# A change to a kernel

A Trainium2 kernel in Tile for eight cores. Each change is traced through the code before it is run; then its result is given, and at the end why.

## The inputs

From the reference program:

~~~python
kernel_name = 'mk_adj_resnorm_d2_adj_r2_7364a3'
~~~

The reference program's inputs, by name, type and shape, before any split over the cores:

~~~text
x: bfloat16 [16, 512, 512]
adj: bfloat16 [16, 512, 512]
L0_gnn_Wq: bfloat16 [512, 512]
L0_gnn_Wk: bfloat16 [512, 512]
L0_gnn_Wv: bfloat16 [512, 512]
L0_gnn_Wo: bfloat16 [512, 512]
L1_gnn_router_w: bfloat16 [512, 4]
L1_gnn_router_b: bfloat16 [4]
L1_gnn_expert_w: bfloat16 [4, 512, 512]
L1_gnn_bn_gamma: bfloat16 [4, 512]
L1_gnn_bn_beta: bfloat16 [4, 512]
~~~

## The kernel

This version passes the check below.

~~~python
import concourse.bass as bass
import concourse.replica_groups as rg
from concourse import mybir
from concourse.libnrt import PhysicalAddress
from concourse.masks import make_identity
AF = mybir.ActivationFunctionType
ALU = mybir.AluOpType
AX = mybir.AxisListType
F32 = mybir.dt.float32
BF = mybir.dt.bfloat16
U32 = mybir.dt.uint32
ENG = mybir.EngineType
NB = 2
D = 512
C = 4
H = 16
SCALE = 512 ** -0.5
EPS = 1e-5
ALL = ("core_a", "core_b", "hbm")
def input_shard_spec():
    return {"x": (ALL, None, None), "adj": (ALL, None, None)}
def _phys(logical):
    return PhysicalAddress.from_phys(rg.logical_to_physical_core_id(logical, 0))
def _mask(a, b):
    return rg.get_dma_mask_from_physical(a.phys, b.phys)
def kernel(tc, ins, outs):
    nc = tc.nc
    out = outs[0]
    x, adj = ins["x"], ins["adj"]
    PS = bass.MemoryType.PSUM
    from contextlib import ExitStack
    with ExitStack() as st:
        const = st.enter_context(tc.tile_pool(name="const", bufs=1))
        big = st.enter_context(tc.tile_pool(name="big", bufs=1))
        work = st.enter_context(tc.tile_pool(name="work", bufs=6))
        small = st.enter_context(tc.tile_pool(name="small", bufs=8))
        psum = st.enter_context(tc.tile_pool(name="psum", bufs=1, space=PS))
        n_ps = [0, 0, 0, 0]
        def at(bank_, shape, dt=F32):
            n_ps[0] += 1
            return psum.tile(shape, dt, name=f"ps{n_ps[0]}", offset=2048 * bank_)
        def slotS(shape):
            n_ps[1] += 1
            return at(2 * ((n_ps[1] - 1) % 3), shape)
        def mm(shape, dt=F32):
            n_ps[2] += 1
            return at(6 + (n_ps[2] - 1) % 2, shape, dt)
        def nat(ap):
            return ap.rearrange("(c p) d -> p c d", p=128)
        xn = [big.tile([128, C, D], BF, name=f"xn{b}") for b in range(NB)]
        WT = {k: const.tile([128, C, D], BF, name=f"WT_{k}") for k in "qkvo"}
        xT = [big.tile([128, C, D], BF, name=f"xT{b}", tag=f"xT{b}") for b in range(NB)]
        aT = [big.tile([128, C, D], BF, name=f"aT{b}") for b in range(NB)]
        Wd = {k: ins["L0_gnn_W" + k] for k in "qkvo"}
        W0 = {k: const.tile([128, D], BF, name=f"W0_{k}") for k in "qk"}
        for k in "qk":
            nc.sync.dma_start(out=W0[k][:], in_=Wd[k][0:128, :])
        nc.scalar.preload_act_table_set("natural_log_exp_and_others")
        nc.sync.dma_start_transpose(out=xT[0][:], in_=x[0])
        nc.sync.dma_start_transpose(out=aT[0][:], in_=adj[0])
        nc.sync.dma_start_transpose(out=WT["v"][:], in_=Wd["v"][:, :])
        for k in "qk":
            nc.sync.dma_start_transpose(out=WT[k][:, :, 128:], in_=Wd[k][128:, :])
        nc.sync.dma_start_transpose(out=xT[1][:], in_=x[1])
        nc.sync.dma_start_transpose(out=aT[1][:], in_=adj[1])
        nc.sync.dma_start_transpose(out=WT["o"][:], in_=Wd["o"][:, :])
        for b in range(NB):
            nc.sync.dma_start(out=xn[b][:], in_=nat(x[b]))
        ident = const.tile([128, 128], BF, name="ident")
        make_identity(nc, ident[:])
        ones = const.tile([128, D], BF, name="ones")
        nc.vector.memset(ones[:], 1.0)
        rw = const.tile([128, C, 4], BF, name="rw")
        rb = const.tile([128, 4], BF, name="rb")
        gb = const.tile([8, D], BF, name="gb")
        nc.sync.dma_start(out=rw[:], in_=ins["L1_gnn_router_w"].rearrange("(c p) e -> p c e", p=128))
        nc.sync.dma_start(
            out=rb[:], in_=ins["L1_gnn_router_b"].rearrange("(o e) -> o e", o=1).broadcast_to([128, 4]))
        nc.sync.dma_start(out=gb[0:4, :], in_=ins["L1_gnn_bn_gamma"][:, :])
        nc.sync.dma_start(out=gb[4:8, :], in_=ins["L1_gnn_bn_beta"][:, :])
        Wx = big.tile([128, 4, C, D], BF, name="Wx")
        nc.sync.dma_start(out=Wx[:], in_=ins["L1_gnn_expert_w"].rearrange("e (c p) k -> p e c k", p=128))
        iota = const.tile([128, 4], F32, name="iota")
        for e in range(4):
            nc.vector.memset(iota[:, e:e + 1], float(e))
        gbT = const.tile([128, C, 8], F32, name="gbT")
        E = [big.tile([128, C, D], BF, name=f"E{b}", tag=f"E{b}") for b in range(NB)]
        QT = [big.tile([128, C, D], BF, name=f"QT{b}", tag=f"QT{b}") for b in range(NB)]
        KT = [big.tile([128, C, D], BF, name=f"KT{b}", tag=f"KT{b}") for b in range(NB)]
        V = [big.tile([128, C, H, 33], BF, name=f"V{b}") for b in range(NB)]
        on = [big.tile([128, C, D], BF, name=f"on{b}", tag=f"on{b}") for b in range(NB)]
        rall = [const.tile([128, C, C, 4], F32, name=f"rall{b}") for b in range(NB)]
        for b in range(NB):
            nc.gpsimd.memset(V[b][:, :, :, 32:33], 1.0)
        oT = [big.tile([128, C, D], BF, name=f"oT{b}") for b in range(NB)]
        x1 = [big.tile([128, C, D], BF, name=f"x1_{b}", tag=f"QT{b}") for b in range(NB)]
        YT = [big.tile([128, C, D], BF, name=f"YT{b}", tag=f"xT{b}") for b in range(NB)]
        gT = [big.tile([128, C, D], BF, name=f"gT{b}", tag=f"on{b}") for b in range(NB)]
        NST, NCH = 8, 8
        idx2 = const.tile([128, NB], F32, name="idx2")
        every_i = const.tile([128, 8, NB], F32, name="every_i")
        every = const.tile([128, 8, NB * NST], F32, name="every")
        stat = const.tile([128, NB, NST], F32, name="stat")
        nc.vector.memset(stat[:], 0.0)
        acc = const.tile([128, C, 2], F32, name="acc")
        junk = const.tile([128, D], BF, name="junk")
        rwf = const.tile([128, C, 4], F32, name="rwf")
        sc8 = [const.tile([128, 8], F32, name=f"sc8{b}") for b in range(NB)]
        mi = [const.tile([128, 8], U32, name=f"mi{b}") for b in range(NB)]
        xr = [const.tile([128, C + 1, 4], F32, name=f"xr{b}") for b in range(NB)]
        ones_f = const.tile([128, 128], F32, name="ones_f")
        nc.gpsimd.memset(ones_f[:], 1.0)
        for b in range(NB):
            nc.vector.memset(sc8[b][:], -3.0e38)
        gsel = [const.tile([128, 2, C], F32, name=f"gsel{b}") for b in range(NB)]
        oneh = [const.tile([128, 4], F32, name=f"oneh{b}") for b in range(NB)]
        eps = const.tile([128, 1], F32, name="eps")
        nc.vector.memset(eps[:], EPS)
        warm = at(5, [128, D])
        for _ in range(5):
            nc.tensor.matmul(warm[:], ones[:, 0:128], ones[:], start=True, stop=True)
        mhalf = const.tile([128, 1], F32, name="mhalf")
        nc.vector.memset(mhalf[:], -0.5)
        mode = ["S"]
        post = ["v"]
        def bank(shape, dt=F32):
            if mode[0] == "S":
                n_ps[3] += 1
                return at((n_ps[3] - 1) % 5, shape, dt)
            return mm(shape, dt)
        def copy(eng, out, in_):
            if eng == "a":
                nc.scalar.copy(out=out, in_=in_)
            else:
                nc.vector.tensor_copy(out=out, in_=in_)
        pending = []
        def flush():
            while pending:
                pending.pop(0)[1]()
        def run(fn, *a):
            name = fn.__name__
            b = next((v for v in a if isinstance(v, int)), None)
            reads, writes = {
                "p_V": ([], ["V", b]), "emit_PV": ([["V", b]], ["on", b]),
                "t_o": ([["on", b]], ["oT", b]), "oproj": ([["oT", b]], None),
                "y_mm": ([], ["YT", b]), "yw": ([["YT", b]], None)}.get(name, ([], None)) if a else ([], None)
            if any(w in reads for w, _ in pending):
                flush()
            after = fn(*a)
            flush()
            if after is not None:
                pending.append((writes, after))
        def now(fn, *a):
            run(fn, *a)
            flush()
        def router_w():
            nc.gpsimd.tensor_scalar(out=rwf[:], in0=rw[:], scalar1=1.0 / 512, scalar2=None, op0=ALU.mult)
            for b in range(NB):
                nc.gpsimd.tensor_scalar(out=xr[b][:, C, :], in0=rb[:], scalar1=1.0 / 128, scalar2=None, op0=ALU.mult)
        def e_adj(b, kc):
            nc.scalar.activation(E[b][:, kc, :], aT[b][:, kc, :], AF.Exp, scale=2.0)
        def p_T(dst, w, b, g, eng="v"):
            ps = bank([128, D])
            for kc in range(C):
                nc.tensor.matmul(ps[:], WT[w][:, kc, g * 128:(g + 1) * 128], xT[b][:, kc, :],
                                 start=kc == 0, stop=kc == C - 1)
            return lambda: copy(eng, dst[:, g, :], ps[:])
        def p_V(b, mc):
            ps = bank([128, D])
            for kc in range(C):
                nc.tensor.matmul(ps[:], xT[b][:, kc, mc * 128:(mc + 1) * 128], WT["v"][:, kc, :],
                                 start=kc == 0, stop=kc == C - 1)
            return lambda: copy("v", V[b][:, mc, :, 0:32], ps[:].rearrange("p (h d) -> p h d", d=32))
        cnt = [0]
        S_of, P_of = {}, {}
        def emit_S(u):
            b, g, mc = u
            S_of[u] = [slotS([128, 2, D]) for _ in range(2)]
            for j in range(4):
                nc.tensor.matmul(S_of[u][j // 2][:, j % 2, :], KT[b][32 * j:32 * j + 32, g, mc * 128:(mc + 1) * 128],
                                 QT[b][32 * j:32 * j + 32, g, :], start=True, stop=True, tile_position=(32 * j, 0))
        def emit_exp(u):
            P_of[u] = work.tile([128, C, D], BF, name="P", bufs=7)
            for hf in range(2):
                nc.scalar.activation(P_of[u][:, 2 * hf:2 * hf + 2, :], S_of[u][hf][:], AF.Exp, scale=SCALE)
            del S_of[u]
        def emit_mult(u, hf):
            b, g, mc = u
            np_ = 1 + (mc + 1) % 2
            for eng, j0, j1 in ([(nc.vector, 2, 4)] if hf else [(nc.gpsimd, 0, np_), (nc.vector, np_, 2)]):
                if j0 == j1:
                    continue
                ebc = E[b][:, mc, :].rearrange("p (o n) -> p o n", o=1).broadcast_to([128, j1 - j0, D])
                eng.tensor_tensor(out=P_of[u][:, j0:j1, :], in0=P_of[u][:, j0:j1, :], in1=ebc, op=ALU.mult)
        def emit_PV(b, g, np_):
            os_ps = mm([128, 2, 4, 33])
            for i in range(2):
                for j in range(4):
                    n0 = (2 * np_ + i) * 128
                    for mc in range(C):
                        nc.tensor.matmul(os_ps[:, i, j, :], P_of[(b, g, mc)][:, j, n0:n0 + 128],
                                         V[b][:, mc, 4 * g + j, :], start=mc == 0, stop=mc == C - 1)
            def after():
                r = rall[b][:, g, 2 * np_:2 * np_ + 2, :]
                nc.vector.reciprocal(out=r, in_=os_ps[:, :, :, 32])
                nc.vector.tensor_tensor(
                    out=on[b][:, 2 * np_:2 * np_ + 2, g * 128:(g + 1) * 128].rearrange("p c (h d) -> p c h d", d=32),
                    in0=os_ps[:, :, :, 0:32],
                    in1=r.rearrange("p c (h o) -> p c h o", o=1).broadcast_to([128, 2, 4, 32]), op=ALU.mult)
            return after
        def t_o(b, g):
            tp = bank([128, D], BF)
            for c in range(C):
                nc.tensor.transpose(tp[:, c * 128:(c + 1) * 128], on[b][:, c, g * 128:(g + 1) * 128], ident[:])
            return lambda: copy("v", oT[b][:, g, :], tp[:])
        def ln_bn(src):
            s6 = small.tile([128, 6], F32, name="s6")
            nc.vector.bn_stats(out=s6[:], in_=src)
            mv = small.tile([128, 2], F32, name="mv")
            nc.vector.bn_aggr(out=mv[:], in_=s6[:])
            return mv
        def ln_rs(mv):
            r = small.tile([128, 1], F32, name="rs")
            nc.scalar.activation(r[:], mv[:, 1:2], AF.Ln, bias=eps[:])
            nc.scalar.activation(r[:], r[:], AF.Exp, scale=-0.5)
            return mv, r
        def ln_rs_p(mv):
            v = small.tile([128, 1], F32, name="ve")
            nc.gpsimd.tensor_scalar(out=v[:], in0=mv[:, 1:2], scalar1=EPS, scalar2=None, op0=ALU.add)
            r = small.tile([128, 1], F32, name="rp")
            nc.gpsimd.tensor_tensor(out=r[:], in0=v[:], in1=mhalf[:], op=ALU.pow)
            return mv, r
        def neg_mean_p(mvr):
            nm = small.tile([128, 1], F32, name="nmp")
            nc.gpsimd.tensor_scalar(out=nm[:], in0=mvr[0][:, 0:1], scalar1=mvr[1][:], scalar2=-1.0, op0=ALU.mult,
                                    op1=ALU.mult)
            return nm
        def ln_apply(dst, src, mvr):
            mv, r = mvr
            nc.vector.tensor_scalar(out=dst, in0=src, scalar1=mv[:, 0:1], scalar2=r[:], op0=ALU.subtract,
                                    op1=ALU.mult)
        z_of = {}
        def oproj(b, c):
            ps = bank([128, D])
            direct = post[0] == "a"
            if direct:
                nc.tensor.matmul(ps[:], ident[:], xn[b][:, c, :], start=True, stop=False)
            for g in range(C):
                nc.tensor.matmul(ps[:], oT[b][:, g, c * 128:(c + 1) * 128], WT["o"][:, g, :],
                                 start=g == 0 and not direct, stop=g == C - 1)
            def after():
                if direct:
                    z_of[b, c] = ps, ln_bn(ps[:])
                else:
                    z = work.tile([128, D], BF, name="z", bufs=4)
                    nc.vector.tensor_tensor(out=z[:], in0=ps[:], in1=xn[b][:, c, :], op=ALU.add)
                    z_of[b, c] = z, ln_bn(z[:])
            return after
        def x1_rs(b, c):
            z, mv = z_of[b, c]
            z_of[b, c] = z, ln_rs(mv)
        def ln_apply_act(dst, src, mvr):
            mv, r = mvr
            nm = small.tile([128, 1], F32, name="nm")
            nc.vector.scalar_tensor_tensor(out=nm[:], in0=mv[:, 0:1], scalar=-1.0, in1=r[:], op0=ALU.mult,
                                           op1=ALU.mult)
            nc.scalar.activation(dst, src, AF.Identity, scale=r[:], bias=nm[:])
        def x1_apply(b, c):
            z, mvr = z_of.pop((b, c))
            (ln_apply_act if post[0] == "a" else ln_apply)(x1[b][:, c, :], z[:], mvr)
        xm_of, rv_of = {}, {}
        def xm_mm(b, c):
            if c == 0:
                xm_of[b] = mm([128, C])
            for kc in range(C):
                nc.tensor.matmul(xm_of[b][:, kc:kc + 1], x1[b][:, c, kc * 128:(kc + 1) * 128], ones[:, 0:1],
                                 start=c == 0 and kc == 0, stop=c == C - 1, skip_group_check=True)
        def xr_mult(b):
            nc.vector.tensor_tensor(
                out=xr[b][:, 0:C, :], in0=rwf[:],
                in1=xm_of[b][:].rearrange("p (c o) -> p c o", o=1).broadcast_to([128, C, 4]), op=ALU.mult)
        def r1(b):
            for c in range(C):
                xm_mm(b, c)
            return lambda: xr_mult(b)
        def r2(b):
            sc_ps = mm([128, C + 1, 4])
            nc.tensor.matmul(sc_ps[:].rearrange("p c e -> p (c e)"), ones_f[:],
                             xr[b][:].rearrange("p c e -> p (c e)"), start=True, stop=True)
            def after():
                nc.vector.tensor_reduce(out=sc8[b][:, 0:4], in_=sc_ps[:].rearrange("p c e -> p e c"), axis=AX.X,
                                        op=ALU.add)
                mx = small.tile([128, 8], F32, name="mx")
                nc.vector.max(out=mx[:], in_=sc8[b][:])
                nc.vector.max_index(out=mi[b][:], in_max=mx[:], in_values=sc8[b][:])
            return after
        def r3(b):
            idx = idx2[:, b:b + 1]
            nc.vector.tensor_copy(out=idx, in_=mi[b][:, 0:1])
            nc.vector.tensor_scalar(out=oneh[b][:], in0=iota[:], scalar1=idx, scalar2=None, op0=ALU.is_equal)
            ohb = oneh[b][:].rearrange("p (o e) -> p o e", o=1).broadcast_to([128, 2 * C, 4])
            ga = small.tile([128, 2 * C, 4], F32, name="ga")
            nc.vector.tensor_tensor(out=ga[:], in0=gbT[:].rearrange("p c (t e) -> p (c t) e", t=2), in1=ohb,
                                    op=ALU.mult)
            nc.vector.tensor_reduce(out=gsel[b][:].rearrange("p t c -> p c t"),
                                    in_=ga[:].rearrange("p (c t) e -> p c t e", t=2), axis=AX.X, op=ALU.add)
        def y_mm(b, kc):
            ps = bank([128, D])
            for c in range(C):
                nc.tensor.matmul(ps[:], x1[b][:, c, kc * 128:(kc + 1) * 128], aT[b][:, c, :],
                                 start=c == 0, stop=c == C - 1)
            return lambda: copy(post[0], YT[b][:, kc, :], ps[:])
        def yw(b, k):
            if k == 0:
                rv_of[b] = nc.tensor.value_load(mi[b][0:1, 0:1], min_val=0, max_val=3)
            ps = at((6, 7, 4, 5)[k], [128, D]) if b else bank([128, D])
            parts = ((0, 256), (256, 512)) if b and k == C - 1 else ((0, 512),)
            for n0, n1 in parts:
                for dc in range(C):
                    w = Wx[:, bass.ds(rv_of[b], 1), dc, k * 128:(k + 1) * 128].rearrange("p o k -> p (o k)")
                    nc.tensor.matmul(ps[:, n0:n1], w, YT[b][:, dc, n0:n1], start=dc == 0, stop=dc == C - 1)
            def after():
                if b == 0:
                    nc.scalar.activation(gT[b][:, k, :], ps[:], AF.Identity, accum_out=acc[:, k, 0:1])
                    return
                s6 = small.tile([128, 2, 6], F32, name="s62")[:, 0:len(parts), :]
                for i, (n0, n1) in enumerate(parts):
                    nc.vector.bn_stats(out=s6[:, i, :], in_=ps[:, n0:n1])
                mean, var = stat[:, b, 2 * k:2 * k + 1], stat[:, b, 2 * k + 1:2 * k + 2]
                nc.vector.bn_aggr(out=stat[:, b, 2 * k:2 * k + 2], in_=s6)
                nc.vector.scalar_tensor_tensor(out=var, in0=mean, scalar=mean, in1=var, op0=ALU.mult, op1=ALU.add)
                nc.scalar.copy(out=gT[b][:, k, :], in_=ps[:])
            return after
        def t_gb():
            tpg = bank([128, C, 8], BF)
            for kc in range(C):
                nc.tensor.transpose(tpg[:, kc, :], gb[:, kc * 128:(kc + 1) * 128], ident[0:8, 0:8])
            nc.vector.tensor_copy(out=gbT[:], in_=tpg[:])
        jobs, chain = [], []
        done_at = {}
        def job(due, cost, fn, *a):
            jobs.append((due, cost, fn, a))
        def link(name, cost, deps, fn, *a):
            chain.append((name, cost, deps, fn, a))
        def next_link(slot):
            for n, (name, cost, deps, fn, a) in enumerate(chain):
                if all(d in done_at and slot >= done_at[d] + gap for d, gap in deps):
                    del chain[n]
                    run(fn, *a)
                    done_at[name] = slot
                    return cost
            return None
        def pour(slot, budget):
            while budget > 0:
                cost = next_link(slot)
                if cost is None:
                    if not jobs:
                        break
                    _, cost, fn, a = jobs.pop(0)
                    run(fn, *a)
                budget -= cost
            return budget
        def pour_due(due):
            while any(d <= due for d, *_ in jobs):
                _, _, fn, a = jobs.pop(0)
                run(fn, *a)
        TC, MC = 0.35, 1.06
        QKV = {"q": QT, "k": KT}
        job(4, MC, p_V, 0, 0)
        for g in range(1, C):
            for i, k in enumerate("qk"):
                job(4 * g - 3 + i, MC, p_T, QKV[k][0], k, 0, g)
                if g == 1:
                    job(4, MC, p_V, 0, 1 + i)
            if g == 1:
                job(4, MC, p_V, 0, 3)
        for k in "qk":
            job(13, MC, p_T, QKV[k][1], k, 1, 0)
        for i in range(C):
            job(14 + i, 0, e_adj, 1, i)
            job(19, MC, p_V, 1, i)
        for g in range(1, C):
            for k in "qk":
                job(13 + 4 * g, MC, p_T, QKV[k][1], k, 1, g)
        job(20, 0.1, t_gb)
        job(20, 0, router_w)
        for c in range(C):
            link(f"o{c}", MC, [("t3", 1)] + ([(f"o{c - 1}", 2)] if c else []), oproj, 0, c)
            link(f"rs{c}", 0, [(f"o{c}", 1)], x1_rs, 0, c)
            link(f"ap{c}", 0, [(f"rs{c}", 1)], x1_apply, 0, c)
        link("r1", 0.6, [(f"ap{c}", 1) for c in range(C)], r1, 0)
        link("r2", 0.1, [("r1", 1)], r2, 0)
        for kc in range(C):
            link(f"y{kc}", MC, [("r1", 0)] if kc < 2 else [("post", 0)], y_mm, 0, kc)
        link("r3", 0, [("r2", 1)], r3, 0)
        chain.sort(key=lambda l: l[1])
        units = [(b, g, mc) for b in range(NB) for g in range(C) for mc in range(C)]
        with tc.manual_schedule(engines={ENG.PE, ENG.Activation, ENG.DVE, ENG.Pool}):
            for k in "qk":
                tw = mm([128, C, 128], BF)
                for kc in range(C):
                    nc.tensor.transpose(tw[:, kc, :], W0[k][:, kc * 128:(kc + 1) * 128], ident[:])
                copy("v", WT[k][:, :, 0:128], tw[:])
            for _ in range(3):
                nc.tensor.matmul(warm[:], ones[:, 0:128], ones[:], start=True, stop=True)
            now(p_T, QT[0], "q", 0, 0, "a")
            now(p_T, KT[0], "k", 0, 0, "v")
            mode[0] = "M"
            emit_S(units[0])
            emit_exp(units[0])
            e_adj(0, 0)
            pv = []
            credit = 0.0
            held = []
            for i, u in enumerate(units):
                b, g, mc = u
                pour_due(i)
                if i + 1 < len(units):
                    if i % 4 == 3:
                        flush()
                    emit_S(units[i + 1])
                    emit_exp(units[i + 1])
                    if i + 1 < C:
                        e_adj(0, i + 1)
                flush()
                emit_mult(u, 0)
                credit = min(credit, 0) + 1.55
                jobs[0:0] = [h for _, h in held if _ <= i]
                held = [(d, h) for d, h in held if d > i]
                if pv:
                    credit = pour(i, credit - 1.2) + 1.2
                    emit_mult(u, 1)
                    pb, pg, ph = pv.pop(0)
                    run(emit_PV, pb, pg, ph)
                    credit -= 0.8
                    if ph == 1:
                        if pb == 0 and pg < C - 1:
                            flush()
                            for c in range(C):
                                nc.sync.dma_start_transpose(out=oT[0][:, pg:pg + 1, c * 128:(c + 1) * 128],
                                                            in_=on[0][:, c, pg * 128:(pg + 1) * 128])
                        else:
                            if pb == 0:
                                done_at["t3"] = i + 1
                            held.append((i + (1 if pb == 0 else 2), (99, TC, t_o, (pb, pg))))
                    credit = pour(i, credit)
                else:
                    credit = pour(i, credit - 0.8) + 0.8
                    emit_mult(u, 1)
                    credit = pour(i, credit)
                if mc == C - 1:
                    pv += [(b, g, 0), (b, g, 1)]
            flush()
            for _, (_, _, fn, a) in held:
                run(fn, *a)
            assert not jobs, jobs
            b = 1
            mode[0], post[0] = "P", "a"
            assert n_ps[1] % 3 == 1
            zp = [at(2 + c, [128, D])[:] for c in range(C)]
            def z_part(c):
                nc.tensor.matmul(zp[c], ident[:], xn[b][:, c, :], start=True, stop=False)
                for g in range(C - 1):
                    nc.tensor.matmul(zp[c], oT[b][:, g, c * 128:(c + 1) * 128], WT["o"][:, g, :],
                                     start=False, stop=False)
            for c in range(2):
                z_part(c)
            while next_link(i + 1) is not None or any(l[0] == "r3" for l in chain):
                i += 1
            assert [l[0] for l in chain] == ["y2", "y3"], chain
            z_part(2)
            for p in pv:
                run(emit_PV, *p)
            flush()
            z_part(3)
            run(t_o, b, C - 1)
            run(y_mm, 0, 2)
            run(y_mm, 0, 3)
            for c in range(C):
                nc.tensor.matmul(zp[c], oT[b][:, C - 1, c * 128:(c + 1) * 128], WT["o"][:, C - 1, :],
                                 start=False, stop=True)
            now(yw, 0, 0)
            s6s, mvr = {}, {}
            def bn(c):
                s6s[c] = small.tile([128, 6], F32, name="s6")
                nc.vector.bn_stats(out=s6s[c][:], in_=zp[c])
            def aggr(c):
                mv = small.tile([128, 2], F32, name="mv")
                nc.vector.bn_aggr(out=mv[:], in_=s6s[c][:])
                mvr[c] = ln_rs_p(mv)
            def x1_act(c):
                nc.scalar.activation(x1[b][:, c, :], zp[c], AF.Identity, scale=mvr[c][1][:],
                                     bias=neg_mean_p(mvr[c])[:])
            bn(0)
            aggr(0)
            x1_act(0)
            bn(1)
            bn(2)
            aggr(1)
            bn(3)
            aggr(2)
            ln_apply(x1[b][:, 1, :], zp[1], mvr[1])
            aggr(3)
            now(yw, 0, 1)
            x1_act(2)
            ln_apply(x1[b][:, 3, :], zp[3], mvr[3])
            y4 = [at(kc, [128, D]) for kc in range(2)]
            def y1_mm(c, kcs):
                for kc in kcs:
                    nc.tensor.matmul(y4[kc][:], x1[b][:, c, kc * 128:(kc + 1) * 128], aT[b][:, c, :],
                                     start=c == 0, stop=c == C - 1)
            xm_mm(b, 0)
            y1_mm(0, (0, 1))
            now(yw, 0, 2)
            y4 += [at(kc, [128, D]) for kc in range(2, C)]
            y1_mm(0, (2, 3))
            for c in range(1, C):
                xm_mm(b, c)
                y1_mm(c, range(C))
            xr_mult(b)
            copy("a", YT[b][:, 0, :], y4[0][:])
            copy("v", YT[b][:, 1, :], y4[1][:])
            copy("a", YT[b][:, 2, :], y4[2][:])
            now(r2, b)
            copy("a", YT[b][:, 3, :], y4[3][:])
            now(yw, 0, 3)
            r3(b)
            for k in range(C):
                nc.scalar.activation(junk[:], gT[0][:, k, :], AF.Square, accum_out=acc[:, k, 1:2])
            nc.vector.tensor_scalar(out=stat[:, 0, 0:8], in0=acc[:].rearrange("p c t -> p (c t)"), scalar1=1.0 / 512,
                                    scalar2=None, op0=ALU.mult)
            nc.gpsimd.tensor_tensor(out=every_i[:, 0, 0:1], in0=rall[1][:, C - 1, C - 1, 3:4], in1=oneh[0][:, 0:1],
                                    op=ALU.mult)
            nc.gpsimd.tensor_copy(out=every[:, 0, 0:1], in_=every_i[:, 0, 0:1])
        def x1_pre(ps, i):
            for k in range(C):
                nc.tensor.matmul(ps[:, k * 128:(k + 1) * 128], ident[:], x1[i // C][:, i % C, k * 128:(k + 1) * 128],
                                 start=k == 0, stop=False, skip_group_check=True)
        groups = [list(range(8))]
        w = const.tile([128, NB, 16], F32, name="w")
        with tc.collective(replica_groups=groups, shared_outs=[every_i[:], every[:]], sems=2) as cc:
            inc = cc.remote_dma_broadcast_einops(every_i[:], idx2[:], remote_sem=cc.sems[0],
                                                 repeat="R p f -> S p R f")
            cc.wait_inc(cc.sems[0], inc, acquire=[every_i[:]])
            with tc.manual_schedule(engines={ENG.PE, ENG.Activation, ENG.DVE}):
                mode[0] = "P"
                for k in range(C):
                    now(yw, 1, k)
                z3 = [at(i, [128, D])[:] for i in range(4)]
                for i in range(4):
                    x1_pre(z3[i], i)
                dummy = at(7, [128, D])
                for _ in range(8):
                    nc.tensor.matmul(dummy[:], ones[:, 0:128], ones[:], start=True, stop=True)
                for i in range(4, 6):
                    z3.append(at(i, [128, D])[:])
                    x1_pre(z3[i], i)
                wc = small.tile([128, NB], F32, name="wc")
                nc.vector.tensor_tensor(
                    out=w[:],
                    in0=every_i[:].rearrange("p r b -> p (r b)").rearrange(
                        "p (o s) -> p o s", o=1).broadcast_to([128, NB, 16]),
                    in1=idx2[:].rearrange("p (b o) -> p b o", o=1).broadcast_to([128, NB, 16]),
                    op=ALU.is_equal)
                nc.vector.tensor_reduce(out=wc[:], in_=w[:], axis=AX.X, op=ALU.add)
                nc.vector.tensor_scalar(out=wc[:], in0=wc[:], scalar1=1.0, scalar2=None, op0=ALU.max)
                nc.vector.reciprocal(out=wc[:], in_=wc[:])
                nc.vector.tensor_tensor(
                    out=w[:], in0=w[:], op=ALU.mult,
                    in1=wc[:].rearrange("p (q o) -> p q o", o=1).broadcast_to([128, NB, 16]))
            inc = cc.remote_dma_broadcast_einops(every[:], stat[:].rearrange("p b f -> p (b f)"),
                                                 remote_sem=cc.sems[1], repeat="R p f -> S p R f")
            cc.wait_inc(cc.sems[1], inc, acquire=[every[:]])
        fint = [big.tile([128, C, D], BF, name=f"fin{b}", tag=f"KT{b}") for b in range(NB)]
        fin = [fint[i // C][:, i % C, :] for i in range(NCH)]
        recv = [big.tile([128, 7, D], BF, name=f"recv{i}") for i in range(NCH)]
        yT = [big.tile([128, C, D], BF, name=f"yT{b}", tag=f"E{b}") for b in range(NB)]
        ev = every[:].rearrange("p r (b f) -> p (r b) f", b=NB)
        AA = [const.tile([128, C], F32, name=f"AA{b}") for b in range(NB)]
        BB = [const.tile([128, C], F32, name=f"BB{b}") for b in range(NB)]
        sm = [const.tile([128, C, 2], F32, name=f"sm{b}") for b in range(NB)]
        va_of = {}
        def norm_1(b):
            pr = small.tile([128, 16, 8], F32, name="pr", bufs=2)
            nc.vector.tensor_tensor(
                out=pr[:], in0=ev, in1=w[:, b, :].rearrange("p (s o) -> p s o", o=1).broadcast_to([128, 16, 8]),
                op=ALU.mult)
            nc.vector.tensor_reduce(out=sm[b][:].rearrange("p k t -> p (k t)"), in_=pr[:].rearrange("p s k -> p k s"),
                                    axis=AX.X, op=ALU.add)
        def norm_2(b):
            va_of[b] = va = small.tile([128, C], F32, name="va")
            nc.vector.tensor_tensor(out=va[:], in0=sm[b][:, :, 0], in1=sm[b][:, :, 0], op=ALU.mult)
            nc.vector.tensor_tensor(out=va[:], in0=sm[b][:, :, 1], in1=va[:], op=ALU.subtract)
        def norm_3(b):
            va = va_of[b]
            nc.scalar.activation(va[:], va[:], AF.Ln, bias=eps[:])
            nc.scalar.activation(va[:], va[:], AF.Exp, scale=-0.5)
            nc.vector.tensor_tensor(out=AA[b][:], in0=va[:], in1=gsel[b][:, 0, :], op=ALU.mult)
        def norm_b(b, eng):
            va = small.tile([128, C], F32, name="vb")
            eng.tensor_tensor(out=va[:], in0=sm[b][:, :, 0], in1=AA[b][:], op=ALU.mult)
            eng.tensor_tensor(out=BB[b][:], in0=gsel[b][:, 1, :], in1=va[:], op=ALU.subtract)
        def relu_act(b, k, n0, n1):
            nc.scalar.activation(yT[b][:, k, n0:n1], gT[b][:, k, n0:n1], AF.Relu,
                                 scale=AA[b][:, k:k + 1], bias=BB[b][:, k:k + 1])
        def z_mm(i):
            b, c = divmod(i, C)
            if i < 6:
                ps = z3[i]
            else:
                ps = at(i, [128, D])[:]
                x1_pre(ps, i)
            for k in range(C):
                nc.tensor.matmul(ps[:, k * 128:(k + 1) * 128], yT[b][:, k, c * 128:(c + 1) * 128], ident[:],
                                 start=False, stop=True, skip_group_check=True)
            return ps
        def relu_dve(b, ks, n0, n1):
            for k in ks:
                nc.vector.tensor_scalar(out=yT[b][:, k, n0:n1], in0=gT[b][:, k, n0:n1], scalar1=sm[b][:, k, 0:1],
                                        scalar2=AA[b][:, k:k + 1], op0=ALU.subtract, op1=ALU.mult)
            for k in ks:
                nc.vector.tensor_scalar(out=yT[b][:, k, n0:n1], in0=yT[b][:, k, n0:n1],
                                        scalar1=gsel[b][:, 1, k:k + 1], scalar2=0.0, op0=ALU.add, op1=ALU.max)
        st_of = {}
        def stats3(i):
            ps = z_mm(i)
            st_of[i] = ps, (ln_rs if i else ln_rs_p)(ln_bn(ps))
        def apply3(i):
            ln_apply(fin[i], *st_of.pop(i))
        with tc.manual_schedule(engines={ENG.PE, ENG.Activation, ENG.DVE, ENG.Pool}):
            norm_1(0)
            norm_2(0)
            norm_3(0)
            norm_b(0, nc.gpsimd)
            relu_dve(0, (0, 1, 2), 0, 128)
            relu_act(0, 3, 0, 128)
            for k in range(C):
                relu_act(0, k, 128, 256)
            norm_1(1)
            stats3(0)
            norm_2(1)
            for k in range(2):
                relu_act(0, k, 256, 512)
            stats3(1)
            apply3(0)
            for k in range(2, C):
                relu_act(0, k, 256, 512)
            norm_3(1)
            apply3(1)
            norm_b(1, nc.vector)
            stats3(2)
            stats3(3)
            for k in range(C):
                relu_act(1, k, 0, 512)
            apply3(2)
            apply3(3)
            stats3(4)
            for i in range(4, NCH):
                if i + 1 < NCH:
                    stats3(i + 1)
                apply3(i)
        ov = out.rearrange("(r b) (c p) d -> b c p r d", b=NB, p=128)
        with tc.collective(replica_groups=groups, shared_outs=[r[:] for r in recv], sems=NCH) as cc:
            for arm in tc.SwitchCoreId([ENG.Pool, ENG.SP], n=128):
                r = arm.logical % 8
                root = arm.logical - r
                dst = _phys(root)
                if r == 0:
                    cc.wait_entry_barrier(synchronizes=[])
                    n_inc = sum(_mask(_phys(root + s), dst).bit_count() for s in range(1, 8))
                    def own(i):
                        b, c = divmod(i, C)
                        nc.sync.dma_start(out=ov[b, c, :, 0, :], in_=fin[i])
                    own(0)
                    for i in range(NCH):
                        b, c = divmod(i, C)
                        if i + 1 < NCH:
                            own(i + 1)
                        cc.wait_inc(cc.sems[i], n_inc, acquire=[recv[i][:]])
                        nc.sync.dma_start(out=ov[b, c, :, 1:8, :], in_=recv[i][:])
                else:
                    for i in range(NCH):
                        cc.remote_dma(recv[i][:, r - 1, :], fin[i], remote_sem=cc.sems[i], pid=dst.pnc,
                                      routing_id=dst.rid, dma_engine_mask=_mask(arm.pa, dst))
~~~

## The check

Each version is built for the chip and then run in the instruction-level simulator with its race detector on. The run must end, and the outputs must be finite and agree with the reference within bounds. A version can fail by a data race, a semaphore race, a deadlock, NaN or inf, wrong values, a read of memory that it has not written, or a refusal by the build. The simulator fills memory that was never written with NaN and refuses most reads of bytes that still belong to an earlier tile. Tile gives a tile its slot at its first write; tiles of one tag take their slots in the order in which the code first writes them, while other ready work may be reordered; a deadlock over slots is found when the kernel is built. The race detector takes semaphore waits and drains, with what follows from them, as order. Queue order serves between TensorE's matmuls and transposes, except in the row-tile case below; on another engine it does not order a compute instruction's write after an earlier compute instruction's read, whatever the distance. It also counts as data races, when nothing orders them, two engines on one PSUM bank and 32-partition quadrant, reads included; two matmuls from different row tiles of one tiling mode into one bank and quadrant; and two Pool instructions in which different Q7 cores both read or both write the same 16 partitions, the cores being counted from each operand's start partition. A wait on an engine's compute instruction covers its earlier compute instructions. Most reads of SBUF or PSUM bytes last written under another tensor's name are refused, padding included.

## Change 1, to the kernel above

~~~diff
--- before.py
+++ after.py
@@ -385,14 +385,13 @@
         job(20, 0.1, t_gb)
         job(20, 0, router_w)
         for c in range(C):
-            link(f"o{c}", MC, [("t3", 1)] + ([(f"o{c - 1}", 2)] if c else []), oproj, 0, c)
+            link(f"o{c}", MC, [("t3", 1)] + ([(f"o{c - 1}", 2 - c % 2)] if c else []), oproj, 0, c)
             link(f"rs{c}", 0, [(f"o{c}", 1)], x1_rs, 0, c)
             link(f"ap{c}", 0, [(f"rs{c}", 1)], x1_apply, 0, c)
         link("r1", 0.6, [(f"ap{c}", 1) for c in range(C)], r1, 0)
         link("r2", 0.1, [("r1", 1)], r2, 0)
         for kc in range(C):
-            link(f"y{kc}", MC, [("r1", 0)] if kc < 2 else [("post", 0)], y_mm, 0, kc)
-        link("r3", 0, [("r2", 1)], r3, 0)
+            link(f"y{kc}", MC, [("r1", 0)], y_mm, 0, kc)
         chain.sort(key=lambda l: l[1])
         units = [(b, g, mc) for b in range(NB) for g in range(C) for mc in range(C)]
         with tc.manual_schedule(engines={ENG.PE, ENG.Activation, ENG.DVE, ENG.Pool}):
@@ -458,27 +457,30 @@
             mode[0], post[0] = "P", "a"
             assert n_ps[1] % 3 == 1
             zp = [at(2 + c, [128, D])[:] for c in range(C)]
-            def z_part(c):
-                nc.tensor.matmul(zp[c], ident[:], xn[b][:, c, :], start=True, stop=False)
-                for g in range(C - 1):
+            def z_part(c, g):
+                if g is None:
+                    nc.tensor.matmul(zp[c], ident[:], xn[b][:, c, :], start=True, stop=False)
+                else:
                     nc.tensor.matmul(zp[c], oT[b][:, g, c * 128:(c + 1) * 128], WT["o"][:, g, :],
-                                     start=False, stop=False)
+                                     start=False, stop=g == C - 1)
+            for c in range(C):
+                z_part(c, None)
+                z_part(c, 0)
+                z_part(c, 1)
+            while next_link(i + 1) is not None:
+                i += 1
+            assert not chain, chain
             for c in range(2):
-                z_part(c)
-            while next_link(i + 1) is not None or any(l[0] == "r3" for l in chain):
-                i += 1
-            assert [l[0] for l in chain] == ["y2", "y3"], chain
-            z_part(2)
+                z_part(c, 2)
             for p in pv:
                 run(emit_PV, *p)
             flush()
-            z_part(3)
+            for c in range(2, C):
+                z_part(c, 2)
             run(t_o, b, C - 1)
-            run(y_mm, 0, 2)
-            run(y_mm, 0, 3)
+            r3(0)
             for c in range(C):
-                nc.tensor.matmul(zp[c], oT[b][:, C - 1, c * 128:(c + 1) * 128], WT["o"][:, C - 1, :],
-                                 start=False, stop=True)
+                z_part(c, C - 1)
             now(yw, 0, 0)
             s6s, mvr = {}, {}
             def bn(c):
~~~

### Trace

1. The diff, in order.
- `link(f"o{c}", ...)`: the gap after `o{c-1}` becomes `2 - c % 2`, so 1, 2, 1 for c = 1, 2, 3. It touches PSUM banks 6/7, the `z` tag (bufs=4) and the link slots.
- `link(f"y{kc}", ...)`: all four now depend on `r1`; y2 and y3 no longer carry the unmet name `post`. The `r3` link is gone.
- `z_part(c, g)` is split into single steps (g None, 0, 1, 2, 3) on `zp`, banks 2 to 5, reading `xn[1]`, `oT[1]` and `WT["o"]`.
- The drain loop loses its `or any(... "r3")` clause, and the assert becomes `not chain`.
- `z_part(c, 2)` goes for c 0, 1 before `emit_PV` and for c 2, 3 after it.
- After `run(t_o, b, C - 1)`, `run(y_mm, 0, 2)` and `run(y_mm, 0, 3)` are removed, a direct `r3(0)` is put in, and the last matmuls become `z_part(c, C - 1)`.

2. Does the shortened drain loop leave links behind, so that `assert not chain` trips? The credits have to be walked. Jobs are popped from the front. Cost 1.06 per matmul job and 1.55 credit per unit give, at i=17, ph=1 of (0,3): `done_at["t3"] = 18`, with credit -0.76 after that trip. At i=18 the remaining jobs are t_o(0,3), t_gb and router_w; all run, leaving 0.34.

3. The links, from there:
- i=19: o0 (18+1).
- i=20: rs0, then o1 (19+1, the new gap).
- i=21: ap0, rs1. o2 needs 22.
- i=22: ap1, o2.
- i=23: rs2, o3 (gap 1), then the held t_o(1,0).
- i=24: ap2, rs3. i=25: ap3.
- i=26: r1 (0.6), budget 0.15 left, so y0 runs and leaves credit -0.11.
- i=27: credit 1.44; `pour(0.64)` runs r2 and y1, the second pour (0.28) runs y2 and leaves -0.78.
- i=28: credit 0.77, nothing is poured, -0.03 after the PV charge.
- i=29: credit 1.52; `pour(0.32)` runs y3. The chain is empty.
- i=30: t_o(1,1). i=31: t_o(1,2), held until 31.

So `assert not jobs` holds, `next_link(32)` returns None on an empty chain, and `assert not chain` holds.

4. Do the closer oproj links overrun a buffer? The post mode is still `"v"`, so oproj goes through `z`, bufs=4, with exactly four tiles z0 to z3. Their PSUM tiles alternate over banks 6 and 7, and `run` flushes the previous evacuation directly after each function. With mode `"M"`, `bank` goes to `mm`, so at most one unevacuated tile sits in the other bank while a new one is written. This holds for r1 followed by y0: `xm_of[0]` takes one bank, y0 the other, and `xr_mult` is flushed after y0's matmuls. Closed by `flush()` after `fn(*a)` in `run`.

5. Banks of `zp`. There are 64 slotS tiles; the last three begin at banks 2, 4 and 0. The final unit holds banks 4-5 and 0-1. `zp` at 2 to 5 therefore waits for exps that were emitted earlier; `emit_exp(units[31])` was issued at i=30. Each zp bank has one open group, opened by `start=True` in `z_part(c, None)`. The Trainium skill's PSUM page says a starting matmul clears the bits of its whole bank only, so interleaving c = 0..3 over four banks is harmless. Closed.

6. Are `oT[1][:, 0..2, :]` written before they are read? t_o(1,0) ran at i=23, t_o(1,1) at 30 and t_o(1,2) at 31. `t_o` only returns the evacuation, `return lambda: copy("v", oT[b][:, g, :], tp[:])`; `run` parks it in `pending`. The `flush()` after the unit loop emits t_o(1,2)'s copy before the first `z_part`. Groups 0, 1 and 2 are written.

7. The same question for group 3. The new sequence is:
- `for p in pv: run(emit_PV, *p)` and `flush()`: `on[1][..., 384:512]` is written and `pending` is empty.
- `z_part(2, 2)`, `z_part(3, 2)`: direct matmuls.
- `run(t_o, b, C - 1)`: `fn` emits four transposes into a bank of 6/7; the inner `flush()` finds nothing; then `pending.append((writes, after))` with writes `["oT", 1]`. The copy is not emitted.
- `r3(0)`: called directly, not through `run`. Its body holds only `nc.vector` instructions and never calls `flush`.
- `for c in range(C): z_part(c, C - 1)`: `nc.tensor.matmul(zp[c], oT[b][:, 3, ...], WT["o"][:, 3, :], stop=True)`, also outside `run`, so the check `if any(w in reads ...)` does not act.
- `now(yw, 0, 0)`: reads are `["YT", 0]`, which does not match `["oT", 1]`; the yw matmuls are emitted, and only then does `flush()` emit the copy into `oT[1][:, 3, :]`.

Thus all four closing matmuls come before the only write of `oT[1][:, 3, :]` in the traced order.

8. Who else could have written those bytes? `oT` is allocated as `big.tile(..., name=f"oT{b}")`, with its own tag and bufs=1. The DMA transposes in the loop write only `oT[0]`, under `pb == 0`. No memset touches it. So group 3 of `oT[1]` holds never-written bytes when read.

9. Could dependency tracking turn this round? The dependencies follow the order in which the instructions are traced. The matmul reads first, so the later copy is ordered after it as a write after a read. There is no race and no cycle: the copy waits for the matmuls, which wait for nothing that the copy makes. `manual_schedule` names PE and DVE, and nothing printed moves the copy forward.

10. How did the earlier sequence avoid this? There `run(y_mm, 0, 2)` followed `run(t_o, b, C - 1)`; its inner `flush()` emitted the parked copy before the closing matmuls. Removing the two y_mm calls removed that flush, and `r3(0)` does not replace it.

11. The remaining place: `r3(0)` reads `mi[0]`, written by r2 at i=27 and flushed, and `gbT`, written by t_gb at i=18. `oneh[0]` and `gsel[0]` are used only later. It closes. `YT[0]` groups 0 to 3 are all copied by the flush after the unit loop, before yw(0, 0).

12. Weighing. The link schedule, the assert, the banks and `r3(0)` hold. The fault is certain on every schedule: four matmuls read `oT[1][:, 3, :]`, 512 bf16 columns per partition, before the only copy that fills them is emitted. The NaN fill would also spread through `zp`, `x1[1]` and the statistics to the outputs, but the first event is the read of unwritten memory. The forecast is a failure by that read, with NaN as the other face of the same fault.

Verdict before the run: it reads memory that it has not written, or goes out of bounds (chance of passing: 3 in 100).

### Result

The version read memory that it had not written, or went out of bounds.

~~~text
concourse.bass_interp.WorkerFailure: Worker process crashed during simulation: 1 (exit code 1), 2 (exit code 1), 3 (exit code 1), 4 (exit code 1), 5 (exit code 1), 6 (exit code 1), 7 (exit code 1), 8 (exit code 1)
Worker 1 raised RuntimeError: Attempt to read data for sbuf tensor oT1_171 (id: 39) accessed memory that's uninitialized
(The other workers' errors are in this exception's `raised`, and on stderr.)
~~~

## Trying a fix

Step 7 of the trace found this fault. The message names `oT_171`'s fuller form `oT1_171` (id: 39), the tile `oT[1]`; the read is likely that of group 3 in `z_part(c, C - 1)`. The parked copy must be emitted first, so `now` takes the place of `run`.

~~~diff
--- before.py
+++ after.py
@@ -478,5 +478,5 @@
             for c in range(2, C):
                 z_part(c, 2)
-            run(t_o, b, C - 1)
+            now(t_o, b, C - 1)
             r3(0)
             for c in range(C):
~~~

`now` flushes directly after the four transposes, so the copy into `oT[1][:, 3, :]` precedes the four closing matmuls, which then wait for it. Groups 0 to 2 are already written before their reads. No tile or bank is added, and the order of bank tiles stays. The remaining risk is a second fault in the moved links or the early `zp` groups that the first one hid; the trace found none. Chance of passing: 92 in 100.

The patched version passed the check.

The run confirms that emitting the copy before the closing matmuls cures the fault and that it hid no second one that this check finds; the patched version was not run on a chip. The added order is only what the data needs, and the moved links and split `z_part` stay. The two `y_mm` calls that once stood on PE between the transposes and these readers do not return. A `flush()` after `r3(0)` would also precede the readers, but was not run. The text before the patch speaks of "`oT_171`'s fuller form"; the message holds only `oT1_171`.

## Why change 1 failed

The deciding rule comes from the code: a parked copy is emitted only by `flush()`, and a `z_part` called outside `run` reaches neither the `reads` test nor a flush. Before the change, the inner `flush()` of `run(y_mm, 0, 2)` protected these lines.

A chip would be harmed too: by the code's order the matmuls would take whatever bytes stood in that part of SBUF, and z, x1 and the outputs for b = 1 would be wrong (not run).

The trace in hindsight. Step 7 decided it, and steps 8 to 10 hold.

The result settles steps 2 and 3 in part: the build passed `assert not jobs` and `assert not chain`, as forecast. It leaves the credit figures untested. Step 9 rested on Tile's tracking by traced order, which the message bears out. The patched version passed with the links, the banks and `r3(0)` as the change left them, so steps 4, 5 and 11 met no fault in the check.

To carry over. When a call is removed from a kernel that parks evacuations in a list, find which call now emits each parked write, and check that it comes before every read issued outside the helper that flushes.
